# A change to a kernel

A Trainium2 kernel in raw Bass. Each change is traced through the code before it is run; then its result is given, and at the end why.

## The inputs

The reference program's inputs, by name, type and shape:

~~~text
x: float32 [4, 1024, 512]
ctx_1024: float32 [4, 1024, 512]
itok_BxS_8_8191: int32 [4, 1024]
itok_BxS2_1_8191: int32 [4, 1024]
mask_BxSxS2_if1: int32 [4, 1024, 1024]
g_xattn: float32 [1]
g_ffn: float32 [1]
L0_xattn_W_q: float32 [512, 512]
L0_xattn_W_k: float32 [512, 512]
L0_xattn_W_v: float32 [512, 512]
L0_xattn_W_o: float32 [512, 512]
L0_ffn_gamma_light: float32 [512]
L0_ffn_wq_light: float32 [512, 512]
L0_ffn_wkv_light: float32 [512, 1024]
L0_ffn_wo_light: float32 [512, 512]
L0_ffn_q_routing_token: float32 [512]
L0_ffn_kv_routing_token: float32 [512]
L0_ffn_gamma_heavy: float32 [512]
L0_ffn_wq_heavy: float32 [512, 512]
L0_ffn_wkv_heavy: float32 [1024, 512]
L0_ffn_wo_heavy: float32 [512, 512]
~~~

## The kernel

This version passes the check below. Parts that the changes do not touch are left out, as marked.

~~~python
from contextlib import ExitStack
import numpy as np
import concourse.bass as bass
from concourse import mybir
F32 = mybir.dt.float32
F16 = mybir.dt.float16
I32 = mybir.dt.int32
ALU = mybir.AluOpType
ACT = mybir.ActivationFunctionType
AX = mybir.AxisListType
P = 128
B, S, D = 4, 1024, 512
NT = S // P
KT = D // P
XH, XD = 16, D // 16
GH = P // XD
NG = XH // GH
FH, FD = 8, D // 8
HP = FH // 2
NQ = 512
LN_EPS = 1e-5
# ... lines 22 to 35 left out
    def sem(self, name):
        return self.ctx.enter_context(self.nc.semaphore(f"{self.phase}_{name}"))
def prime(eng, *sems):
    for sem in sems:
        eng.sem_inc(sem, 1)
def after(eng, sem, count):
    eng.wait_ge(sem, count + 1)
def alone(eng, passed):
    eng.sem_inc(passed, 1)
class Chain:
    def __init__(self, eng, sem, base=0):
        self.eng, self.sem, self.base, self.n = eng, sem, base, 0
    def mark(self, ins):
        ins.then_inc(self.sem, 1)
        self.n += 1
        return self.base + self.n
    def wait(self):
        self.eng.wait_ge(self.sem, self.base + self.n)
def prepare_weights(nc, t, keep):
    with ExitStack() as ctx:
        m = Memory(nc, ctx, "w")
        natural = m.sb("natural", [P, 6, KT, D])
        turned = m.sb("turned", [P, 6, KT, D])
# ... lines 59 to 76 left out
        def _(sp):
# ... lines 78 to 90 left out
            for i in range(3):
                for g in range(NG):
                    sp.dma_start(t["xattn_wt"][g, i], turned[:, i, :, g * P:(g + 1) * P]).then_inc(stored, 16)
            sp.dma_start(t["xattn_wo_t"], turned[:, 3]).then_inc(stored, 16)
            for hp in range(HP):
                half, at = hp // 2, (hp % 2) * 2 * P
                cols = turned[:, 4 + half, :, at:at + 2 * P].rearrange("p k (h s d) -> p k h s d", h=2, s=2)
                for s in range(2):
                    for h in range(2):
                        sp.dma_start(t["heavy_wt"][hp, 1 + s, :, :, h * FD:(h + 1) * FD],
                                     cols[:, :, h, s]).then_inc(stored, 16)
# ... lines 102 to 105 left out
            sp.wait_ge(stored, 16 * (3 * NG + 1 + HP * 4 + HP + 1))
        @block.gpsimd
        def _(pool):
            nc.gpsimd.memset(keep["ident"][:], 0.0).then_inc(ident_made, 1)
# ... lines 110 to 113 left out
            nc.gpsimd.memset(keep["minus_half"][:], -0.5).then_inc(consts_made, 1)
# ... lines 115 to 124 left out
        def _(act):
# ... lines 126 to 132 left out
            act.activation(keep["gates"][:], gate_in[:], ACT.Tanh).then_inc(gated, 1)
            for n in range(N_TURN):
# ... lines 135 to 137 left out
                if which >= 4:
                    act.activation(dst, tp[:, n % 2].rearrange("p o c -> p (o c)"), ACT.Copy,
                                   scale=gam[:, 1, kt:kt + 1]).then_inc(copied, 1)
# ... lines 141 to 143 left out
        def _(dve):
# ... lines 145 to 151 left out
            for o in range(KT):
                dve.tensor_scalar(natural[:, 0, o], natural[:, 0, o], q_scale[:, o:o + 1], None,
                                  ALU.mult).then_inc(scaled, 1)
            dve.wait_ge(small_loaded, 64)
            for k in range(KT):
                dve.tensor_scalar(wqh[:, k], wqh[:, k], gam[:, 1, k:k + 1], -float(FD) ** -0.5,
                                  ALU.mult, ALU.mult).then_inc(scaled, 1)
                for i in range(3):
                    dve.tensor_scalar(light_w[:, i, k], light_w[:, i, k], gam[:, 0, k:k + 1], None,
                                      ALU.mult).then_inc(scaled, 1)
        @block.tensor
        def _(pe):
# ... lines 164 to 166 left out
            for n in range(N_TURN):
# ... lines 168 to 170 left out
                for o in range(KT):
                    ins = pe.transpose(tp[:, n % 2, o], natural[:, which, o, kt * P:(kt + 1) * P], keep["ident"][:])
                ins.then_inc(transposed, 1)
def cross_attention(nc, t, keep, batches=B):
    with ExitStack() as ctx:
        m = Memory(nc, ctx, "x")
        ctx_t = m.sb("ctx_t", [P, KT, S])
        xn_t = m.sb("xn_t", [P, KT, S])
        dist = m.sb("dist", [P, NT, S])
        prob = m.sb("prob", [P, 3, S])
        prob_t = m.sb("prob_t", [P, 2, GH, NT, 2 * P])
        attn_t = m.sb("attn_t", [P, NG, S])
        w_qk = m.sb("w_qk", [P, 2, KT, P])
        w_v = m.sb("w_v", [P, KT, P])
        part = m.sb("part", [P, 2, S], F16)
        q_stack = m.sb("q_stack", [P, 2, GH, S], F16)
        k_stack = m.sb("k_stack", [P, 2, GH, S], F16)
# ... lines 188 to 193 left out
        den_t = m.sb("den_t", [P, 2 * P])
        stats = m.sb("stats", [P, NT, 6])
        mean_var = m.sb("mean_var", [P, NT, 2])
        small = m.sb("small", [P, 6, NT])
        route = m.sb("route", [P, 2, NT])
# ... lines 199 to 213 stand in the diff
        spare_ps = m.ps("spare_ps", [P, 512])
        x_in, c_in, mask_in, pos_in = m.sem("x_in"), m.sem("c_in"), m.sem("mask_in"), m.sem("pos_in")
        x_again, k_in, out_stored = m.sem("x_again"), m.sem("k_in"), m.sem("out_stored")
        q_in = [m.sem(f"q_in{c}") for c in range(2)]
        w_qk_in, w_v_in, w_o_in = m.sem("w_qk_in"), m.sem("w_v_in"), m.sem("w_o_in")
        dve_did, pool_did = m.sem("dve_did"), m.sem("pool_did")
        turned, turned_out = m.sem("turned"), m.sem("turned_out")
        qk_made, v_made = m.sem("qk_made"), m.sem("v_made")
        high_done, low_done, v_out = m.sem("high_done"), m.sem("low_done"), m.sem("v_out")
        scored, biased, exped = m.sem("scored"), m.sem("biased"), m.sem("exped")
        turn_a, turn_b, out_a, out_b = m.sem("turn_a"), m.sem("turn_b"), m.sem("out_a"), m.sem("out_b")
# ... lines 225 to 231 stand in the diff
        ALL = NG * STEPS
        PER_PAIR = 2 * GH
        GP = STEPS // PER_PAIR
# ... lines 235 to 245 stand in the diff
        ATTEND_AT = {1: (0, 3), 2: (3, 6), 5: (6, NT)}
        def window_of(n, stage):
            for w, at in enumerate(WINDOW_AT):
                first = n - stage
                if first >= 0 and first % PER_PAIR == at:
                    g, pair = divmod(first // PER_PAIR, GP)
                    kind = WINDOWS[2 * pair + w]
                    if kind and (kind[0] == "v" or g + 1 < NG):
# ... lines 254 to 258 left out
        def _(sp):
# ... lines 260 to 263 left out
            def stack_up(b, g, kind, c):
                after(sp, low_done, b * QK_PARTS + qk_part(g, kind, c) + 1)
                cols = slice(0, S) if kind == "k" else slice(c * 512, (c + 1) * 512)
                for r in range(4):
                    for j in range(GH):
                        which = r // 2 if kind == "k" else r % 2
                        stack = k_stack if kind == "k" else q_stack
                        sp.dma_start(stack[r * XD:(r + 1) * XD, g % 2, j, cols],
# ... lines 272 to 277 stand in the diff
                sp.dma_start(xs, t["x"][bass.ds(b, 1)].rearrange("a (t p) d -> p (a t) d", p=P)).then_inc(x_in, 16)
                sp.dma_start(kpos_i, t["itok_BxS2_1_8191"][bass.ds(b, 1)].to_broadcast([P, S])).then_inc(pos_in, 16)
                sp.dma_start(pos_i[:], t["itok_BxS_8_8191"][bass.ds(b, 1)].rearrange("a (t p) -> p (a t)", p=P),
                             allow_slow_non_contiguous=True).then_inc(pos_in, 16)
                sp.dma_start(mask, t["mask_BxSxS2_if1"][bass.ds(b, 1)].rearrange("a (t p) s -> p (a t) s", p=P)
# ... lines 283 to 286 left out
                for g in range(NG):
                    if g + 1 < NG:
                        sp.wait_ge(qk_made, b * QK_PARTS + 4 * g + 4)
                        load_qk(g + 1)
                        sp.wait_ge(v_made, b * V_PARTS + 2 * g + 2)
                        load_v(g + 1)
# ... lines 293 to 320 stand in the diff
                    cols = q % NT * GH
                    nc.gpsimd.tensor_scalar(den[:, q % 2], row_sum[:, cols:cols + GH], 1.0, 1.0,
                                            ALU.add, ALU.mult).then_inc(den_made, 1)
                    after(pool, den_turned, b * NG * NT + max(q - 1, 0))
                    pool.wait_ge(inverted, b * NG * NT + q + 1)
                    alone(pool, passed)
# ... lines 327 to 337 stand in the diff
                        act.wait_ge(turned, b * TURNS + first + i + 1)
                        act.activation(dst[:, :, i * P:(i + 1) * P], turn_ps[:, i % 2], ACT.Copy).then_inc(turned_out, 1)
                def high(g, kind, c, src):
                    act.wait_ge(qk_made, b * QK_PARTS + qk_part(g, kind, c) + 1)
                    if kind == "q" and c == 0:
                        act.wait_ge(k_in, (b * NG + g + 1) * 256)
                    elif kind == "k" and c == 0:
                        if g:
                            for h in range(2):
                                act.wait_ge(q_in[h], (b * NG + g) * 256)
                        else:
                            after(act, scored, b * ALL)
                    act.activation(part[:, 0, c * 512:(c + 1) * 512], src, ACT.Copy).then_inc(high_done, 1)
                def expo(n):
                    after(act, biased, b * ALL + n + 1)
                    s = n % STEPS
                    act.activation(prob[:, n % 3], prob[:, n % 3], ACT.Exp, scale=-1.0, bias=neg_max[:, s:s + 1],
                                   accum_out=row_sum[:, s:s + 1]).then_inc(exped, 1)
                def inverse_out(pair):
                    after(act, den_turned, b * NG * NT + 2 * pair + 2)
                    after(act, normed, b * PAIRS + pair)
                    act.activation(den_t[:], spare_ps[:, 0:2 * P], ACT.Copy).then_inc(den_out, 1)
                turn_out(0, ctx_t)
                turn_out(NT, xn_t)
# ... lines 362 to 367 stand in the diff
                        expo(n + 1)
                    if n % PER_PAIR == 0:
                        after(act, attended, b * PAIRS + max(pair - 1, 0))
                    act.wait_ge(turn_a, b * ALL + n + 1)
                    half = n // GH % 2
                    act.activation(prob_t[:, pair % 2, n % GH, 0:4, half * P:(half + 1) * P], turn_ps[:, 0],
                                   ACT.Copy).then_inc(out_a, 1)
# ... lines 375 to 377 left out
                    if w and w[1] == "v":
                        act.wait_ge(v_made, b * V_PARTS + 2 * w[0] + w[2] + 1)
                        after(act, attended, b * PAIRS + w[0] * GP)
                        act.activation(v_g[:, 4 * w[2]:4 * w[2] + 4], spare_ps[:].rearrange("p (i o) -> p i o", o=P),
                                       ACT.Copy).then_inc(v_out, 1)
# ... lines 383 to 407 stand in the diff
                    dve.tensor_tensor(part[:, 1, cols], src, part[:, 0, cols], ALU.subtract).then_inc(low_done, 1)
                def bias(n):
                    g, s = divmod(n, STEPS)
                    qt, j = divmod(s, GH)
                    after(dve, scored, b * ALL + n + 1)
                    if n >= 3:
                        dve.wait_ge(turn_b, b * ALL + n - 2)
                    alone(dve, passed)
                    dve.tensor_tensor_reduce(out=prob[:, n % 3], in0=dist[:, qt], in1=score_ps[:, n % 2],
                                             scale=keep["slopes"][:, g * GH + j:g * GH + j + 1], scalar=3.0e38,
                                             op0=ALU.add, op1=ALU.min,
                                             accum_out=neg_max[:, s:s + 1]).then_inc(biased, 1)
                def invert(q):
                    dve.wait_ge(den_made, b * NG * NT + q + 1)
                    after(dve, widened, b * NG * NT + max(q - 1, 0))
                    dve.reciprocal(inv[:, q % 2], den[:, q % 2]).then_inc(inverted, 1)
                def norm(pair):
                    g, at = divmod(pair, GP)
                    after(dve, attended, b * PAIRS + pair + 1)
                    after(dve, den_out, b * PAIRS + pair + 1)
# ... lines 428 to 434 stand in the diff
                dve.wait_ge(mask_in, (b + 1) * 16)
                for i in range(NT):
                    done.mark(dve.tensor_scalar(dist[:, i], mask[:, i], 0.0, MASKED, ALU.is_equal, ALU.mult))
                done.wait()
                for i in range(NT):
                    done.mark(dve.scalar_tensor_tensor(dist[:, i], kpos_neg, pos_f[:, i:i + 1], dist[:, i],
                                                       ALU.add, ALU.add))
# ... lines 442 to 449 stand in the diff
                        bias(n + 2)
                    if at == 0:
                        after(dve, attended, b * PAIRS + max(pair - 1, 0))
                    dve.wait_ge(turn_b, b * ALL + n + 1)
                    half = n // GH % 2
                    dve.tensor_copy(prob_t[:, pair % 2, n % GH, 4:8, half * P:(half + 1) * P], turn_ps[:, 1]
                                    ).then_inc(out_b, 1)
                    if n and n % GH == 0:
                        invert(n // GH - 1)
                    if at == 6 and pair:
                        norm(pair - 1)
                    w = window_of(n, 2)
                    if w and w[1] != "v":
# ... lines 463 to 504 stand in the diff
                    if k == KT - 1:
                        ins.then_inc(qk_made, 1)
                def fill(w, stage):
                    g, kind, c = w
                    if stage == 0:
                        if kind == "v":
                            after(pe, low_done, b * QK_PARTS + 4 * g + 4)
                            pe.wait_ge(w_v_in, (b * NG + g + 1) * 16)
                            if c:
                                pe.wait_ge(v_out, b * V_PARTS + 2 * g + 1)
                        else:
                            pe.wait_ge(v_out, b * V_PARTS + 2 * g)
                            after(pe, low_done, b * QK_PARTS + qk_part(g, kind, c))
                            pe.wait_ge(w_qk_in, (b * NG + g + 1) * 16)
                        after(pe, den_out, b * PAIRS + done_pairs[0])
# ... lines 520 to 530 left out
                def score(n):
                    g, s = divmod(n, STEPS)
# ... lines 533 to 535 left out
                    if s == 0:
                        pe.wait_ge(k_in, (b * NG + g + 1) * 256)
                        pe.wait_ge(q_in[0], (b * NG + g + 1) * 256)
                    if s == STEPS // 2:
                        pe.wait_ge(q_in[1], (b * NG + g + 1) * 256)
                    for c in range(2):
                        ins = pe.matmul(score_ps[:, n % 2, c * 512:(c + 1) * 512], q_stack[:, g % 2, j, qt * P:(qt + 1) * P],
                                        k_stack[:, g % 2, j, c * 512:(c + 1) * 512], start=True, stop=True)
                    ins.then_inc(scored, 1)
# ... lines 545 to 550 left out
                def attend(pair, first, last):
# ... lines 552 to 561 left out
                    if last == NT:
                        ins.then_inc(attended, 1)
# ... lines 564 to 567 left out
                pe.wait_ge(dve_did, b * DVE_BATCH + 3 * NT + 1)
                turn_rows(NT, xs)
                after(pe, turned_out, b * TURNS + 2 * NT)
                pe.wait_ge(w_qk_in, (b * NG + 1) * 16)
                after(pe, x1_made, b * NT)
                for n, (kind, c) in enumerate((("k", 0), ("k", 1), ("q", 0), ("q", 1))):
                    for k in range(KT):
                        project(0, kind, c, score_ps[:, n // 2, c * 512:(c + 1) * 512], k)
# ... lines 576 to 579 left out
                for n in range(ALL):
# ... lines 581 to 583 left out
                    for h, (sem, out) in enumerate(((turn_a, out_a), (turn_b, out_b))):
                        after(pe, out, b * ALL + n)
                        for k in range(4):
                            ins = pe.transpose(turn_ps[:, h, k], prob[:, n % 3, (4 * h + k) * P:(4 * h + k + 1) * P],
                                               keep["ident"][:])
# ... lines 589 to 600 left out
                    for stage in range(2):
                        w = window_of(n, stage)
                        if w:
                            fill(w, stage)
                attend(PAIRS - 1, 0, NT)
                turn_inverses(PAIRS - 1)
# ... lines 607 to 623 stand in the diff
        W = D // P
        w_qkv = m.sb("w_qkv", [P, 3, KT, D])
        w_o = m.sb("w_o", [P, KT, D])
        y_t = m.sb("y_t", [P, 2, KT, D])
        x1 = m.sb("x1", [P, 2, W, D])
        qk_t = m.sb("qk_t", [P, 2, 2, KT, D])
# ... lines 630 to 632 left out
        attn_t = m.sb("attn_t", [P, 2, HP, P])
# ... lines 634 to 636 left out
        score_ps = m.ps("score_ps", [P, 2, HP, P])
        turn_ps = m.ps("turn_ps", [P, 2, HP, P])
# ... lines 639 to 641 left out
        G = 2 * B
        s = keep["route_s"][:].rearrange("p w b t -> p (w b) t")
        log_k, minus_a, part_max, s_max = (m.sb(name, [P, G]) for name in ("log_k", "minus_a", "part_max", "s_max"))
        most, most_k, part_sum, log_sum = (m.sb(name, [P, G]) for name in ("most", "most_k", "part_sum", "log_sum"))
        x, e, score_f, rest = (m.sb(name, [P, G, NT]) for name in ("x", "e", "score_f", "rest"))
# ... lines 647 to 649 left out
        hit = m.sb("hit", [P, S])
# ... lines 651 to 653 left out
        CH = NT // 2
        rows = m.sb("rows", [P, 2, CH, D])
# ... lines 656 to 659 left out
        projected, proj_out = m.sem("projected"), m.sem("proj_out")
        scored, topped, shifted, exped = m.sem("scored"), m.sem("topped"), m.sem("shifted"), m.sem("exped")
        summed, inverted, scaled = m.sem("summed"), m.sem("inverted"), m.sem("scaled")
        turned, turned_out, attended, attn_out = m.sem("turned"), m.sem("turned_out"), m.sem("attended"), m.sem("attn_out")
        out_made, result = m.sem("out_made"), m.sem("result")
        dve_did, top_parts, top_all, stepped = m.sem("dve_did"), m.sem("top_parts"), m.sem("top_all"), m.sem("stepped")
# ... lines 666 to 671 left out
        passed = m.sem("passed")
# ... lines 673 to 675 left out
        ALL = 2 * W
# ... lines 677 to 679 left out
        RANKS = {1: 6, 2: 6, 3: 6, 4: 4, 5: 4, 6: 3, 7: 3}
# ... lines 681 to 688 left out
        def batches(eng, body):
# ... lines 690 to 695 left out
        def _(sp):
# ... lines 697 to 713 left out
            def body(b, last):
# ... lines 715 to 717 left out
                else:
# ... lines 719 to 721 left out
                    sp.dma_start(all_scores[:], t["scores"].unsqueeze(0).to_broadcast([P, B * NT, P])).then_inc(scores_in, 16)
                for half in range(2):
# ... lines 724 to 728 left out
                    sp.dma_start(t["mid"][bass.ds(b, 1), half * D:(half + 1) * D]
                                 .rearrange("a (t p) d -> p (a t) d", p=P), x1[:, half]).then_inc(stored[half], 16)
# ... lines 731 to 742 left out
        def _(pool):
            def scale(nw, w):
# ... lines 745 to 748 left out
            def scatter(b):
                pool.wait_ge(ranked, b + 1)
                for i in range(NT):
# ... lines 752 to 754 left out
                    nc.gpsimd.indirect_dma_start(
                        t["q_rows"], bass.IndirectOffsetOnAxis(keep["place"][:, b, i:i + 1], 0),
                        rows[:, c, i % CH], None, bounds_check=B * NQ - 1, oob_is_err=False).then_inc(scattered[c], 16)
# ... lines 758 to 764 left out
            nc.gpsimd.partition_all_reduce(s_max[:], part_max[:], P, bass.bass_isa.ReduceOp.max).then_inc(top_all, 1)
# ... lines 766 to 771 left out
        def _(act):
# ... lines 773 to 783 left out
            def expo(nw, w):
                after(act, shifted, nw + 1)
                act.activation(prob[:, w % 2], prob[:, w % 2], ACT.Exp, scale=float(FD) ** -0.5).then_inc(exped, 1)
            def body(b, last):
                for w in range(ALL):
# ... lines 789 to 806 left out
                    act.activation(prob_t[:, w % 2], turn_ps[:], ACT.Copy).then_inc(turned_out, 1)
# ... lines 808 to 812 left out
                    act.activation(attn_t[:, w % 2], attn_ps[:], ACT.Copy).then_inc(attn_out, 1)
# ... lines 814 to 824 left out
        def _(dve):
            prime(dve, result, shifted)
            def shift(nw, w):
                after(dve, scored, nw + 1)
                dve.reduce_max(top[:, w % 2], heads(score_ps[:]), AX.X).then_inc(topped, 1)
# ... lines 830 to 832 left out
                dve.tensor_tensor(heads(prob[:, w % 2]), heads(score_ps[:]),
                                  top[:, w % 2].unsqueeze(2).to_broadcast([P, FH, P]), ALU.subtract).then_inc(shifted, 1)
# ... lines 835 to 839 left out
            def clip(j):
# ... lines 841 to 845 left out
                step.wait()
# ... lines 847 to 852 left out
            def renew(j):
                dve.wait_ge(r_logged, j + 1)
                dve.wait_ge(stepped, (j + 1) * MARKS)
                dve.tensor_tensor(minus_a[:], log_sum[:], most_k[:], ALU.add).then_inc(renewed, 1)
            own = Chain(dve, dve_did)
            def final_scores():
                dve.wait_ge(renewed, ITERS - 1)
                own.mark(dve.tensor_tensor(x[:], s, wide(minus_a[:]), ALU.subtract))
                own.wait()
                dve.tensor_scalar(x[:], x[:], 0.0, None, ALU.min).then_inc(final_set, 1)
            def factors():
                dve.wait_ge(r_scored, 1)
                own.mark(dve.tensor_scalar(rest[:], score_f[:], -1.0, 1.0, ALU.mult, ALU.add))
                own.wait()
                own.mark(dve.tensor_tensor(keep["factor"][:].rearrange("p w b t -> p (w b) t"), score_f[:], rest[:], ALU.add))
                own.wait()
# ... lines 869 to 873 left out
            def rank_tile(n):
# ... lines 875 to 888 left out
                own.wait()
                if i == NT - 1:
                    own.mark(dve.reduce_sum(rank[:, b], counts[:, b * NT:(b + 1) * NT], AX.X))
                    own.wait()
                    own.mark(dve.tensor_scalar(far[:, b], rank[:, b], float(NQ), float(OUT_OF_RANGE), ALU.is_ge, ALU.mult))
                    own.wait()
                    own.mark(dve.scalar_tensor_tensor(far[:, b], rank[:, b], float(b * NQ), far[:, b], ALU.add, ALU.add))
                    own.wait()
                    dve.tensor_copy(keep["place"][:, b], far[:, b]).then_inc(ranked, 1)
            def body(b, last):
                for w in range(ALL):
# ... lines 900 to 919 left out
                    dve.scalar_tensor_tensor(x1[:, half, w % W], proj_ps[:, 1], keep["gates"][:, 1:2],
                                             x1[:, half, w % W], ALU.mult, ALU.add).then_inc(result, 1)
                    if last and w in RANKS:
                        dve.wait_ge(scores_in, 16)
                        first = sum(RANKS[u] for u in RANKS if u < w)
# ... lines 925 to 932 left out
            own.wait()
# ... lines 934 to 941 left out
        def _(pe):
            prime(pe, projected, scored, attended, turned)
            def project(n, half, i, dst):
# ... lines 945 to 950 left out
                ins.then_inc(projected, 1)
# ... lines 952 to 954 left out
            def score(n, nw, w):
# ... lines 956 to 964 left out
                ins.then_inc(scored, 1)
            def body(b, last):
                for w in range(ALL):
# ... lines 968 to 980 left out
                    elif w == 0:
                        pe.wait_ge(r_scored, 1)
                        pe.transpose(sum_ps[0:B * NT, P:2 * P], score_f[:, 0:B].rearrange("p b t -> p (b t)"),
                                     keep["ident"][:]).then_inc(r_turned, 1)
# ... lines 985 to 988 left out
                    ins.then_inc(turned, 1)
# ... lines 990 to 1000 left out
                    ins.then_inc(attended, 1)
# ... lines 1002 to 1024 left out
def heavy_attention(nc, t, keep):
    with ExitStack() as ctx:
        m = Memory(nc, ctx, "h")
        QT = NQ // P
# ... lines 1029 to 1035 left out
        q_stack = m.sb("q_stack", [P, 2, 2, NQ], F16)
        k_stack = m.sb("k_stack", [P, 2, 2, 2, S], F16)
# ... lines 1038 to 1041 left out
        attn_t = m.sb("attn_t", [P, HP, NQ])
# ... lines 1043 to 1048 left out
        score_ps = m.ps("score_ps", [P, 2, S])
        turn_ps = m.ps("turn_ps", [P, 2, 4, P])
# ... lines 1051 to 1057 left out
        scored, topped, exped = m.sem("scored"), m.sem("topped"), m.sem("exped")
        turn_a, turn_b, out_a, out_b = m.sem("turn_a"), m.sem("turn_b"), m.sem("out_a"), m.sem("out_b")
        inverted, widened, inv_turned, inv_out = (m.sem(n) for n in ("inverted", "widened", "inv_turned", "inv_out"))
        attended, normed, projected, proj_out = (m.sem(n) for n in ("attended", "normed", "projected", "proj_out"))
        passed = m.sem("passed")
        block = ctx.enter_context(nc.Block())
        STEPS = QT * 2
        ALL = HP * STEPS
# ... lines 1066 to 1077 left out
        def _(sp):
# ... lines 1079 to 1082 left out
            def stack_up(b, g):
                after(sp, low_done, b * PARTS + 3 * g + 1)
                for h in range(2):
                    rows = slice(h * FD, (h + 1) * FD)
# ... lines 1087 to 1090 left out
                for h in range(2):
                    rows = slice(h * FD, (h + 1) * FD)
# ... lines 1093 to 1096 left out
            with sp.Fori(0, B) as b:
# ... lines 1098 to 1100 left out
                sp.dma_start(y_t[:], t["yn_t"][bass.ds(b, 1)].rearrange("a p k s -> p (a k) s")).then_inc(y_in, 16)
# ... lines 1102 to 1115 left out
        def _(pool):
            prime(pool, widened)
            with pool.Fori(0, B * HP) as it:
# ... lines 1119 to 1121 left out
                nc.gpsimd.tensor_scalar(inv_wide[:], inv[:].unsqueeze(2).to_broadcast([P, QT * 2, FD]),
                                        1.0, 1.0, ALU.mult, ALU.mult).then_inc(widened, 1)
        @block.scalar
        def _(act):
            prime(act, exped, out_a, inv_out, proj_out)
            with act.Fori(0, B) as b:
# ... lines 1128 to 1134 left out
                def expo(n):
# ... lines 1136 to 1139 left out
                    act.activation(prob[:, n % 3], score_ps[:, n % 2], ACT.Exp, scale=-1.0, bias=neg_max[:, g % 2, s:s + 1],
                                   accum_out=row_sum[:, g % 2, s:s + 1]).then_inc(exped, 1)
# ... lines 1142 to 1145 left out
                for i in range(QT):
                    act.wait_ge(rows_turned, b * QT + i + 1)
                    act.activation(xq_t[:, :, i * P:(i + 1) * P], turn_ps[:, i % 2], ACT.Copy).then_inc(rows_turned_out, 1)
# ... lines 1149 to 1151 left out
                for n in range(ALL):
# ... lines 1153 to 1158 left out
                    act.activation(prob_t[:, g % 2, n % 2, 0:4, s // 2 * P:s // 2 * P + P], turn_ps[:, 0],
                                   ACT.Copy).then_inc(out_a, 1)
# ... lines 1161 to 1166 left out
                for i in range(QT):
                    act.wait_ge(projected, b * QT + i + 1)
                    act.activation(out_rows[:, i], score_ps[:, i % 2, 0:D], ACT.Copy).then_inc(proj_out, 1)
        @block.vector
        def _(dve):
            prime(dve, v_out, out_b, normed, low_done)
            with dve.Fori(0, B) as b:
                def low(g, n, src):
                    dve.wait_ge(high_done, b * PARTS + 3 * g + n + 1)
                    cols = slice(n * 512, (n + 1) * 512)
# ... lines 1177 to 1336 left out
def combine(nc, t, keep):
    with ExitStack() as ctx:
        m = Memory(nc, ctx, "c")
        mid = m.sb("mid", [P, B, NT, D])
# ... lines 1341 to 1388 left out
        keep = {
            "ident": m.sb("ident", [P, P]), "ones": m.sb("ones", [P, P]),
            "before": m.sb("before", [P, P]), "after": m.sb("after", [P, P]),
            "minus_half": m.sb("minus_half", [P, NT]), "slopes": m.sb("slopes", [P, XH]),
            "gates": m.sb("gates", [P, 2]), "route_s": m.sb("route_s", [P, 2, B, NT]),
            "factor": m.sb("factor", [P, 2, B, NT]), "q_gate": m.sb("q_gate", [P, B, NT]),
# ... lines 1395 to 1422 left out
~~~

## The check

Each version is built for the chip and then run in the instruction-level simulator with its race detector on. The run must end, and the outputs must be finite and agree with the reference within bounds. A version can fail by a data race, a semaphore race, a deadlock, NaN or inf, wrong values, a read of memory that it has not written, or a refusal by the build. The simulator fills memory that was never written with NaN and refuses most reads of bytes that still belong to an earlier tile. The race detector takes semaphore waits and drains, with what follows from them, as order. Queue order serves between TensorE's matmuls and transposes, except in the row-tile case below; on another engine it does not order a compute instruction's write after an earlier compute instruction's read, whatever the distance. It also counts as data races, when nothing orders them, two engines on one PSUM bank and 32-partition quadrant, reads included; two matmuls from different row tiles of one tiling mode into one bank and quadrant; and two Pool instructions in which different Q7 cores both read or both write the same 16 partitions, the cores being counted from each operand's start partition. A wait on an engine's compute instruction covers its earlier compute instructions. Most reads of SBUF or PSUM bytes last written under another tensor's name are refused, padding included.

## Change 1, to the kernel above

~~~diff
--- before.py
+++ after.py
@@ -199,15 +199,16 @@
         pos_i = m.sb("pos_i", [P, NT], I32)
         pos_f = m.sb("pos_f", [P, NT])
         flat = prob_t[:].rearrange("p a b c d -> p (a b c d)")
-        xs = flat[:, 0:NT * D].rearrange("p (t d) -> p t d", d=D)
-        cs = flat[:, NT * D:2 * NT * D].rearrange("p (t d) -> p t d", d=D)
-        rest = flat[:, 2 * NT * D:]
-        mask = rest.bitcast(I32).rearrange("p (t s) -> p t s", s=S)
-        junk = rest[:, 0:D]
-        tokens = rest[:, D:3 * D].rearrange("p (w d) -> p w d", d=D)
-        wo_t = rest[:, 3 * D:(3 + KT) * D].rearrange("p (k d) -> p k d", d=D)
+        x_rows, x1_rows, xs, cs = (flat[:, i * NT * D:(i + 1) * NT * D].rearrange("p (t d) -> p t d", d=D)
+                                   for i in range(4))
+        mask = dist[:].bitcast(I32)
         kpos_i = prob[:, 0].bitcast(I32)
         kpos_neg = prob[:, 1]
+        assert NG % 2 == 0
+        wo_t = q_stack[:, 0].rearrange("p j s -> p (j s)").bitcast(F32).rearrange("p (k d) -> p k d", d=D)
+        k_memory = k_stack[:, 0].rearrange("p j s -> p (j s)").bitcast(F32)
+        tokens = k_memory[:, 0:2 * D].rearrange("p (w d) -> p w d", d=D)
+        junk = k_memory[:, 2 * D:3 * D]
         score_ps = m.ps("score_ps", [P, 2, S])
         turn_ps = m.ps("turn_ps", [P, 2, KT, P])
         attn_ps = m.ps("attn_ps", [P, 512])
@@ -225,7 +226,9 @@
         den_made, inverted, widened = m.sem("den_made"), m.sem("inverted"), m.sem("widened")
         den_turned, den_out = m.sem("den_turned"), m.sem("den_out")
         attended, normed = m.sem("attended"), m.sem("normed")
-        projected, x1_made = m.sem("projected"), m.sem("x1_made")
+        projected, x1_made, end_did = m.sem("projected"), m.sem("x1_made"), m.sem("end_did")
+        var_set, var_out, square_set, square_out = (m.sem(n) for n in ("var_set", "var_out", "square_set", "square_out"))
+        rows_ready, settled = m.sem("rows_ready"), m.sem("settled")
         passed = m.sem("passed")
         block = ctx.enter_context(nc.Block())
         STEPS = NT * GH
@@ -235,11 +238,8 @@
         PAIRS = ALL // PER_PAIR
         QK_PARTS = NG * 4
         V_PARTS = NG * 2
-        LN_MARKS = 3 * NT + 1
-        TO_END = LN_MARKS + 2 + 2 * NT
-        TO_SQUARES = TO_END + LN_MARKS + NT + 1
-        DVE_BATCH = TO_SQUARES + 2 * NT + 1 + NT
-        POOL_BATCH = 3
+        DVE_BATCH = 3 * NT + 1 + 2 + 2 * NT
+        END_BATCH = 6 * NT + 1
         TURNS = 3 * NT
         WINDOWS = [("v", 0), ("v", 1), ("k", 0), ("k", 1), None, ("q", 0), ("q", 1), None]
         WINDOW_AT = (3, 6)
@@ -272,6 +272,7 @@
                                      part[j * XD:(j + 1) * XD, which, cols]
                                      ).then_inc(k_in if kind == "k" else q_in[c], 16)
             with sp.Fori(0, batches) as b:
+                after(sp, attended, b * PAIRS)
                 load_qk(0)
                 load_v(0)
                 sp.dma_start(cs, t["ctx_1024"][bass.ds(b, 1)].rearrange("a (t p) d -> p (a t) d", p=P)).then_inc(c_in, 16)
@@ -293,28 +294,24 @@
                         stack_up(b, g + 1, "k", 1)
                         stack_up(b, g + 1, "q", 0)
                         stack_up(b, g + 1, "q", 1)
-                after(sp, attended, (b + 1) * PAIRS)
-                sp.dma_start(xs, t["x"][bass.ds(b, 1)].rearrange("a (t p) d -> p (a t) d", p=P)).then_inc(x_again, 16)
+                after(sp, scored, (b + 1) * ALL - STEPS)
                 sp.dma_start(wo_t, t["xattn_wo_t"]).then_inc(w_o_in, 16)
                 for i, n in enumerate(("L0_ffn_q_routing_token", "L0_ffn_kv_routing_token")):
                     sp.dma_start(tokens[:, i], t[n].rearrange("(a n) -> a n", a=1).to_broadcast([P, D])
                                  ).then_inc(w_o_in, 16)
-                sp.wait_ge(dve_did, (b + 1) * DVE_BATCH)
-                sp.dma_start(t["x1"][bass.ds(b, 1)].rearrange("a (t p) d -> p (a t) d", p=P), cs).then_inc(out_stored, 16)
-                sp.dma_start(t["yn"][bass.ds(b, 1)].rearrange("a (t p) d -> p (a t) d", p=P), xs).then_inc(out_stored, 16)
-                after(sp, turned_out, (b + 1) * TURNS)
-                sp.dma_start(t["yn_t"][bass.ds(b, 1)].rearrange("a p k s -> p (a k) s"), xn_t[:]).then_inc(out_stored, 16)
-                sp.wait_ge(out_stored, (b + 1) * 48)
-                alone(sp, passed)
+                after(sp, attended, (b + 1) * PAIRS - 1)
+                sp.dma_start(x_rows, t["x"][bass.ds(b, 1)].rearrange("a (t p) d -> p (a t) d", p=P)).then_inc(x_again, 16)
         @block.gpsimd
         def _(pool):
             prime(pool, widened)
             with pool.Fori(0, batches) as b:
-                def power(slot, at):
-                    pool.wait_ge(dve_did, b * DVE_BATCH + at)
-                    nc.gpsimd.tensor_tensor(small[:, slot + 1], small[:, slot], keep["minus_half"][:], ALU.pow
-                                            ).then_inc(pool_did, 1)
-                power(0, 2 * NT + 1)
+                def power(slot, cols, out_sem):
+                    nc.gpsimd.tensor_tensor(small[:, slot + 1, cols], small[:, slot, cols], keep["minus_half"][:, cols],
+                                            ALU.pow).then_inc(out_sem, 1)
+                pool.wait_ge(dve_did, b * DVE_BATCH + 2 * NT + 1)
+                power(0, slice(0, NT), pool_did)
+                pool.wait_ge(out_stored, b * 48 + 16)
+                alone(pool, settled)
                 for q in range(NG * NT):
                     pool.wait_ge(exped, b * ALL + (q + 1) * GH)
                     alone(pool, passed)
@@ -327,11 +324,17 @@
                     nc.gpsimd.tensor_scalar(den_wide[:, q % 2],
                                             inv[:, q % 2].unsqueeze(2).to_broadcast([P, GH, XD]), 1.0, 1.0,
                                             ALU.mult, ALU.mult).then_inc(widened, 1)
-                power(2, TO_END + 2 * NT + 1)
-                power(4, TO_SQUARES)
+                for k in range(NT + 1):
+                    if k < NT:
+                        pool.wait_ge(var_set, b * NT + k + 1)
+                        power(2, slice(k, k + 1), var_out)
+                    if k:
+                        pool.wait_ge(square_set, b * NT + k)
+                        power(4, slice(k - 1, k), square_out)
         @block.scalar
         def _(act):
             prime(act, turned_out, out_a, den_out)
+            act.dma_start(den_t[:], t["x"][0, 0:P, 0:2 * P]).then_inc(out_stored, 16)
             with act.Fori(0, batches) as b:
                 def turn_out(first, dst):
                     for i in range(NT):
@@ -362,6 +365,7 @@
                 for n, (kind, c) in enumerate((("k", 0), ("k", 1), ("q", 0), ("q", 1))):
                     high(0, kind, c, score_ps[:, n // 2, c * 512:(c + 1) * 512])
                 expo(0)
+                act.wait_ge(settled, b + 1)
                 for n in range(ALL):
                     pair = n // PER_PAIR
                     if n + 1 < ALL:
@@ -383,25 +387,18 @@
                     elif w:
                         high(*w, spare_ps[:])
                 inverse_out(PAIRS - 1)
-                turn_out(2 * NT, xn_t)
+                turn_out(2 * NT, attn_t)
+                after(act, turned_out, (b + 1) * TURNS)
+                act.dma_start(t["yn_t"][bass.ds(b, 1)].rearrange("a p k s -> p (a k) s"), attn_t[:]).then_inc(out_stored, 16)
+                act.wait_ge(rows_ready, (b + 1) * NT)
+                act.dma_start(t["yn"][bass.ds(b, 1)].rearrange("a (t p) d -> p (a t) d", p=P), x_rows).then_inc(out_stored, 16)
+                after(act, x1_made, (b + 1) * NT)
+                act.dma_start(t["x1"][bass.ds(b, 1)].rearrange("a (t p) d -> p (a t) d", p=P), x1_rows).then_inc(out_stored, 16)
         @block.vector
         def _(dve):
             prime(dve, normed, biased, x1_made, out_b, low_done)
             with dve.Fori(0, batches) as b:
                 done = Chain(dve, dve_did, b * DVE_BATCH)
-                def layer_norm(rows, slot):
-                    for i in range(NT):
-                        done.mark(dve.bn_stats(stats[:, i], rows[:, i]))
-                    done.wait()
-                    alone(dve, passed)
-                    for i in range(NT):
-                        done.mark(dve.bn_aggr(mean_var[:, i], stats[:, i]))
-                    done.wait()
-                    done.mark(dve.tensor_scalar(small[:, slot], mean_var[:, :, 1], LN_EPS, None, ALU.add))
-                    dve.wait_ge(pool_did, b * POOL_BATCH + slot // 2 + 1)
-                    for i in range(NT):
-                        done.mark(dve.tensor_scalar(xs[:, i], rows[:, i], mean_var[:, i, 0:1],
-                                                    small[:, slot + 1, i:i + 1], ALU.subtract, ALU.mult))
                 def low(g, kind, c, src):
                     dve.wait_ge(high_done, b * QK_PARTS + qk_part(g, kind, c) + 1)
                     cols = slice(c * 512, (c + 1) * 512)
@@ -428,7 +425,18 @@
                     dve.tensor_tensor(attn_t[:, g, at * 2 * P:(at + 1) * 2 * P], attn_ps[:, 0:2 * P], den_t[:],
                                       ALU.mult).then_inc(normed, 1)
                 dve.wait_ge(x_in, (b + 1) * 16)
-                layer_norm(xs, 0)
+                for i in range(NT):
+                    done.mark(dve.bn_stats(stats[:, i], xs[:, i]))
+                done.wait()
+                alone(dve, passed)
+                for i in range(NT):
+                    done.mark(dve.bn_aggr(mean_var[:, i], stats[:, i]))
+                done.wait()
+                done.mark(dve.tensor_scalar(small[:, 0], mean_var[:, :, 1], LN_EPS, None, ALU.add))
+                dve.wait_ge(pool_did, b + 1)
+                for i in range(NT):
+                    done.mark(dve.tensor_scalar(xs[:, i], xs[:, i], mean_var[:, i, 0:1], small[:, 1, i:i + 1],
+                                                ALU.subtract, ALU.mult))
                 dve.wait_ge(pos_in, (b + 1) * 32)
                 done.mark(dve.tensor_scalar(kpos_neg, kpos_i, -1.0, None, ALU.mult))
                 done.mark(dve.tensor_copy(pos_f[:], pos_i[:]))
@@ -442,8 +450,10 @@
                 for n, (kind, c) in enumerate((("k", 0), ("k", 1), ("q", 0), ("q", 1))):
                     low(0, kind, c, score_ps[:, n // 2, c * 512:(c + 1) * 512])
                 done.wait()
+                assert done.n == DVE_BATCH
                 bias(0)
                 bias(1)
+                dve.wait_ge(settled, b + 1)
                 for n in range(ALL):
                     pair, at = divmod(n, PER_PAIR)
                     if n + 2 < ALL:
@@ -463,42 +473,64 @@
                         low(*w, spare_ps[:])
                 invert(NG * NT - 1)
                 norm(PAIRS - 1)
+                end = Chain(dve, end_did, b * END_BATCH)
                 dve.wait_ge(x_again, (b + 1) * 16)
-                for i in range(NT):
-                    dve.wait_ge(projected, b * NT + i + 1)
-                    dve.scalar_tensor_tensor(cs[:, i], score_ps[:, i % 2, 0:D], keep["gates"][:, 0:1], xs[:, i],
-                                             ALU.mult, ALU.add).then_inc(x1_made, 1)
-                after(dve, x1_made, (b + 1) * NT)
-                layer_norm(cs, 2)
-                done.wait()
-                for i in range(NT):
-                    done.mark(dve.tensor_tensor_reduce(out=junk, in0=xs[:, i], in1=xs[:, i], scale=1.0, scalar=0.0,
-                                                       op0=ALU.mult, op1=ALU.add, accum_out=mean_var[:, i, 0:1]))
-                    done.wait()
-                done.mark(dve.tensor_scalar(small[:, 4], mean_var[:, :, 0], 1e-24, 1.0 / D, ALU.max, ALU.mult))
                 dve.wait_ge(w_o_in, (b + 1) * 48)
-                for w in range(2):
-                    for i in range(NT):
-                        done.mark(dve.tensor_tensor_reduce(out=junk, in0=xs[:, i], in1=tokens[:, w], scale=1.0,
-                                                           scalar=0.0, op0=ALU.mult, op1=ALU.add,
-                                                           accum_out=route[:, w, i:i + 1]))
-                        done.wait()
-                done.mark(dve.tensor_copy(keep["route_s"][:, :, bass.ds(b, 1), :], route[:].unsqueeze(2)))
-                dve.wait_ge(pool_did, (b + 1) * POOL_BATCH)
-                for i in range(NT):
-                    done.mark(dve.tensor_scalar(xs[:, i], xs[:, i], small[:, 5, i:i + 1], None, ALU.mult))
-                assert done.n == DVE_BATCH
+                for k in range(NT + 2):
+                    new, mid, old = (i if 0 <= i < NT else None for i in (k, k - 1, k - 2))
+                    if new is not None:
+                        dve.wait_ge(projected, b * NT + new + 1)
+                        dve.scalar_tensor_tensor(x1_rows[:, new], score_ps[:, new % 2, 0:D], keep["gates"][:, 0:1],
+                                                 x_rows[:, new], ALU.mult, ALU.add).then_inc(x1_made, 1)
+                    if mid is not None:
+                        dve.wait_ge(var_out, b * NT + mid + 1)
+                        end.mark(dve.tensor_scalar(x_rows[:, mid], x1_rows[:, mid], mean_var[:, mid, 0:1],
+                                                   small[:, 3, mid:mid + 1], ALU.subtract, ALU.mult))
+                    if new is not None:
+                        after(dve, x1_made, b * NT + new + 1)
+                        end.mark(dve.bn_stats(stats[:, new], x1_rows[:, new]))
+                    if mid is not None or new is not None:
+                        end.wait()
+                        alone(dve, passed)
+                    if new is not None:
+                        end.mark(dve.bn_aggr(mean_var[:, new], stats[:, new]))
+                    if mid is not None:
+                        end.mark(dve.tensor_tensor_reduce(out=junk, in0=x_rows[:, mid], in1=x_rows[:, mid], scale=1.0,
+                                                          scalar=0.0, op0=ALU.mult, op1=ALU.add,
+                                                          accum_out=small[:, 0, mid:mid + 1]))
+                    end.wait()
+                    if new is not None:
+                        dve.tensor_scalar(small[:, 2, new:new + 1], mean_var[:, new, 1:2], LN_EPS, None, ALU.add
+                                          ).then_inc(var_set, 1)
+                    if mid is not None:
+                        dve.tensor_scalar(small[:, 4, mid:mid + 1], small[:, 0, mid:mid + 1], 1e-24, 1.0 / D,
+                                          ALU.max, ALU.mult).then_inc(square_set, 1)
+                    if old is not None:
+                        for w in range(2):
+                            end.wait()
+                            alone(dve, passed)
+                            end.mark(dve.tensor_tensor_reduce(out=junk, in0=x_rows[:, old], in1=tokens[:, w], scale=1.0,
+                                                              scalar=0.0, op0=ALU.mult, op1=ALU.add,
+                                                              accum_out=route[:, w, old:old + 1]))
+                        dve.wait_ge(square_out, b * NT + old + 1)
+                        dve.tensor_scalar(x_rows[:, old], x_rows[:, old], small[:, 5, old:old + 1], None, ALU.mult
+                                          ).then_inc(rows_ready, 1)
+                end.wait()
+                end.mark(dve.tensor_copy(keep["route_s"][:, :, bass.ds(b, 1), :], route[:].unsqueeze(2)))
+                assert end.n == END_BATCH
         @block.tensor
         def _(pe):
             prime(pe, scored, attended, den_turned)
             with pe.Fori(0, batches) as b:
+                def turn_row(first, rows, i):
+                    if i >= 2:
+                        after(pe, turned_out, b * TURNS + first + i - 1)
+                    for k in range(KT):
+                        ins = pe.transpose(turn_ps[:, i % 2, k], rows[:, i, k * P:(k + 1) * P], keep["ident"][:])
+                    ins.then_inc(turned, 1)
                 def turn_rows(first, rows):
                     for i in range(NT):
-                        if i >= 2:
-                            after(pe, turned_out, b * TURNS + first + i - 1)
-                        for k in range(KT):
-                            ins = pe.transpose(turn_ps[:, i % 2, k], rows[:, i, k * P:(k + 1) * P], keep["ident"][:])
-                        ins.then_inc(turned, 1)
+                        turn_row(first, rows, i)
                 def project(g, kind, c, out, k):
                     w, src = (1, ctx_t) if kind == "k" else (0, xn_t)
                     ins = pe.matmul(out, w_qk[:, w, k], src[:, k, c * 512:(c + 1) * 512], start=k == 0, stop=k == KT - 1)
@@ -607,17 +639,20 @@
                 after(pe, normed, (b + 1) * PAIRS)
                 after(pe, biased, (b + 1) * ALL)
                 pe.wait_ge(w_o_in, (b + 1) * 48)
-                for i in range(NT):
-                    if i >= 2:
-                        after(pe, x1_made, b * NT + i - 1)
-                    for k in range(KT):
-                        ins = pe.matmul(score_ps[:, i % 2, 0:D], attn_t[:, k, i * P:(i + 1) * P], wo_t[:, k],
-                                        start=k == 0, stop=k == KT - 1)
-                    ins.then_inc(projected, 1)
-                pe.wait_ge(dve_did, (b + 1) * DVE_BATCH)
-                after(pe, out_a, (b + 1) * ALL)
-                after(pe, out_b, (b + 1) * ALL)
-                turn_rows(2 * NT, xs)
+                for i in range(NT + 3):
+                    if i == 3:
+                        after(pe, out_a, (b + 1) * ALL)
+                        after(pe, out_b, (b + 1) * ALL)
+                    if i < NT:
+                        if i >= 2:
+                            after(pe, x1_made, b * NT + i - 1)
+                        for k in range(KT):
+                            ins = pe.matmul(score_ps[:, i % 2, 0:D], attn_t[:, k, i * P:(i + 1) * P], wo_t[:, k],
+                                            start=k == 0, stop=k == KT - 1)
+                        ins.then_inc(projected, 1)
+                    if i >= 3:
+                        pe.wait_ge(rows_ready, b * NT + i - 2)
+                        turn_row(2 * NT, x_rows, i - 3)
 def light_attention_and_route(nc, t, keep):
     with ExitStack() as ctx:
         m = Memory(nc, ctx, "l")
~~~

### Trace

**Step 1. The diff in order.**
- Views: `x_rows, x1_rows, xs, cs` each take a quarter of `prob_t`. `mask` moves onto `dist`, `wo_t` onto `q_stack[:, 0]`, and `tokens` and `junk` onto `k_stack[:, 0]`.
- Semaphores: `end_did`, `var_set`, `var_out`, `square_set`, `square_out`, `rows_ready` and `settled` are added.
- Constants: `DVE_BATCH` shrinks, `END_BATCH` is 49, and `POOL_BATCH` goes.
- SP: the batch head waits `attended`; the tail loads `wo_t`, tokens and `x_rows`. The three stores and `sp.wait_ge(out_stored, (b + 1) * 48)` leave SP.
- Pool: `power` works on column slices, and `settled` is raised after an `out_stored` wait.
- ACT: a load into `den_t` precedes the loop. `yn_t` is built in `attn_t`, and the three stores are issued here.
- DVE: the first layer norm is written inline, and the tail is a pipeline of rows `new`, `mid`, `old`.
- PE: the tail interleaves projections with transposes of `x_rows`.

**Step 2. Sizes of the views.** `prob_t` holds 2·4·8·256 = 16384 fp32 per partition, and four views of 8·512 = 4096 fill it. `x_rows` and `x1_rows` are slot 0; `xs` and `cs` are slot 1. `q_stack[:, 0]` is 4·1024 fp16, or 2048 fp32, exactly `wo_t`. `tokens` (1024) and `junk` (512) fit in the 2048 of `k_memory`. `mask` has the 8·1024 shape of `dist`. No view leaves its tensor or changes the tensor's name.

**Step 3. Can the tail loads overwrite live slots?** `after(sp, scored, (b + 1) * ALL - STEPS)` in batch 0 waits for 97. With one priming increment, that is 96 scores, so groups 0 to 2 are scored. Slot 0 of the stacks was last read by group 2, and group 3 uses slot 1. For `x_rows`, `after(sp, attended, (b + 1) * PAIRS - 1)` waits for 16, which is pairs 0 to 14. Pair 14 is the last user of `prob_t` slot 0. Both loads are ordered.

**Step 4. The batch head.** `after(sp, attended, b * PAIRS)` needs 1 at b = 0, which `prime(pe, scored, attended, den_turned)` supplies. At b = 1 it needs 17, so pair 15 is done and slot 1 is free for `xs` and `cs`. `bias` reads `dist` before the `biased` increment that leads through `exped`, the transposes and the copies to `attended`, so the `mask` load is behind it. Whether PE waits for the previous batch's copies out of `turn_ps` before `cs` is transposed depends on lines 564 to 567, which are left out.

**Step 5. `settled`.** Pool waits `out_stored` at `b * 48 + 16`: 16 at b = 0 from the `den_t` load, and 64 at b = 1 from that load plus three stores. ACT and DVE wait `settled` before their main loops, hence before writing `prob_t`, `den_t` or `attn_t`. Reuse from batch to batch is closed by `act.wait_ge(settled, b + 1)` and its DVE counterpart.

**Step 6. `attn_t` as the `yn_t` buffer.** PE projects row i from `attn_t[:, k, i * P:(i + 1) * P]` at trip i and transposes that row of `x_rows` at trip i + 3. ACT overwrites those columns only after the `turned` increment of the transpose. A wait on that PE instruction covers the earlier matmul. For rows 0 and 1, the `out_a` and `out_b` waits at `i == 3` free `turn_ps`; later rows use `turned_out`.

**Step 7. Counts.** The first DVE part marks 8 + 8 + 1 + 8 + 2 + 8 + 8 = 43, and `DVE_BATCH` is 24 + 1 + 2 + 16 = 43. Each tail row marks normalize, `bn_stats`, `bn_aggr`, the square sum and two routes. Six times eight, plus the copy to `route_s`, is 49, which agrees with the assert.

**Step 8. DVE tail, trip k = 0 (new = 0).** `scalar_tensor_tensor` reads `x_rows[:, 0]`, writes `x1_rows[:, 0]` and increments `x1_made`. `after(dve, x1_made, b * NT + new + 1)` precedes `bn_stats`, and `end.wait()` precedes `bn_aggr` (marks 1 and 2). Another `end.wait()` precedes `small[:, 2, 0:1]`. Pool takes `var_set` and answers `var_out`.

**Step 9. Trip k = 1 (new = 1, mid = 0).** The normalize writes `x_rows[:, 0]`. Its earlier reader was the k = 0 `scalar_tensor_tensor`, covered by the `x1_made` wait. It takes mark 3, `bn_stats` mark 4, then `end.wait()`. `bn_aggr` takes mark 5 and the square sum mark 6, followed by `end.wait()`. `small[:, 4, 0:1]` raises `square_set` to 1, so Pool can set `square_out` to 1 from here on.

**Step 10. Trip k = 2 (old = 0), batch 0.** Marks 7 to 10 come from rows 1 and 2 and are waited. For w = 0: `end.wait()` for 10, then a reduction with `in0=x_rows[:, old]`, mark 11. For w = 1: `end.wait()` for 11, then the second reduction with the same `in0`, mark 12. The next lines are `dve.wait_ge(square_out, b * NT + old + 1)` and `dve.tensor_scalar(x_rows[:, old], x_rows[:, old], small[:, 5, old:old + 1]...)`.

Does anything make that write wait for mark 12? The wait loop stands before each reduction, so no wait for 12 follows the second one. `square_out` 1 follows `square_set` 1 from trip 1, before this reduction was issued, so it says nothing about it. `alone(dve, passed)` only increments, and before the reduction.

The Trainium skill's VectorE page says that the drain after each op is a start-to-start gap and not a data-visibility fence, and the check says that queue order on this engine does not order a write after an earlier read. The read of `x_rows[:, 0]` by mark 12 and the in-place scaling of the same 512 elements are therefore unordered. The removed code had `done.wait()` after every route reduction.

**Step 11. Other trips.** At k = 5 (old = 3) and k = 9 (old = 7) the same two lines follow each other; the next `end.wait()` comes only after the write. The w = 0 read is covered by the wait in w = 1. So eight rows per batch carry this pair, on every schedule.

**Step 12. The last batch's stores.** Pool's wait at b = 3 is 160, which covers batch 2. The final total is 208, and no printed line of this phase waits for it, though the removed SP line waited for every batch. The next phase reuses this SBUF. Whether block exit covers such DMAs is not printed; this is a second, less certain suspicion of a race.

**Step 13. Pool tail.** At k = 0 Pool waits `var_set` 1; at k = 1 it waits `var_set` 2, then `square_set` 1. DVE at k = 1 waits only `var_out` 1 before raising both, and at k = 2 needs `var_out` 2 and `square_out` 1, so no cycle forms.

**Step 14. Weighing.** Sizes, counts and batch-to-batch reuse hold. The unordered read and in-place write of `x_rows[:, old]` is certain and occurs first in batch 0, trip 2. The unawaited last stores come later and rest on unseen behaviour. The forecast is a data race reported on VectorE in the tail of the first batch.

Verdict before the run: it fails with a data race (chance of passing: 6 in 100).

### Result

The version read memory that it had not written, or went out of bounds.

~~~text
RuntimeError: Attempt to read data for sbuf tensor x_attn_t (id: 29) accessed memory that's potentially conflicting with
  - l_counts (line 33, 
~~~

## Trying a fix

Step 12: cut after "line 33,", the message has a read of `x_attn_t` (id 29) meeting `l_counts` of the next phase; it is the last `yn_t` store. ACT must wait for `16 + batches * 48` before leaving. Step 10's read-then-write also needs `end.wait()`.

~~~diff
--- before.py
+++ after.py
@@ -395,4 +395,5 @@
                 after(act, x1_made, (b + 1) * NT)
                 act.dma_start(t["x1"][bass.ds(b, 1)].rearrange("a (t p) d -> p (a t) d", p=P), x1_rows).then_inc(out_stored, 16)
+            act.wait_ge(out_stored, batches * 48 + 16)
         @block.vector
         def _(dve):
@@ -513,4 +514,5 @@
                                                               scalar=0.0, op0=ALU.mult, op1=ALU.add,
                                                               accum_out=route[:, w, old:old + 1]))
+                        end.wait()
                         dve.wait_ge(square_out, b * NT + old + 1)
                         dve.tensor_scalar(x_rows[:, old], x_rows[:, old], small[:, 5, old:old + 1], None, ALU.mult
~~~

One load and three stores in each of four batches make 208, so the new wait ends exactly when all have landed, and no later increment follows it. The added `end.wait()` covers the second reduction's read of `x_rows[:, old]` and adds no mark, so `END_BATCH` stays 49. Neither wait closes a cycle. The risk left is a race in left-out lines, such as the hand-over of `turn_ps` between batches, which the early stop could have hidden. Chance of passing: 80 in 100.

The patched version passed the check.

The run confirms that the reported fault is cured; the patched version was not run on a chip. The ACT wait keeps ACT in the phase until the last stores have landed, as the removed line did on SP. That the other engines are held at the block's exit until then is not printed; the removed SP wait leaned on the same thing. The check's sentence on a write after an earlier read asks for the step 10 wait, but no run shows the need, and no message names the pair. It adds order beyond the reported fault, holding the scaling behind the second reduction.

## Why change 1 failed

The rule that decides is the check's refusal of bytes last written under another tensor's name. Before the change, `sp.wait_ge(out_stored, (b + 1) * 48)` awaited the stores of every batch, the last included, inside the loop.

On a chip nothing would order the store's read before the new write. The Trainium skill's DMA page gives only the completion semaphore as an author's ordering, so `yn_t` could be stored wrong; not run.

The trace in hindsight. Step 12 reached the real place and counted it correctly, 160 against 208, but called it "less certain" and named a data race. The removed SP wait and the check's sentence on bytes last written under another tensor's name pointed to a refused read. Nothing printed lets block exit stand in for a DMA's completion wait.

Step 10 was ranked first. Its counts are right, and by the check's sentence on a write after an earlier read the pair is unordered in the failing version. What was false is the forecast in step 14 and the verdict, a data race reported in the tail of the first batch: the run was refused at a read of `x_attn_t`, and no run reported the pair. The patched version orders the pair, so its pass does not decide whether the check would have reported it. Nor does it settle anything about the chip: the stale cases measured on the VectorE page that step 10 cites are reads after writes, not this order.

Step 5 is too wide where it says that DVE waits `settled` before writing `prob_t`: the first layer norm writes `xs`, in slot 1 of `prob_t`, before that wait. The stores of `x_rows` and `x1_rows` read slot 0, and the `yn_t` store reads `attn_t`, so no fault follows from it.

To carry over. When a change turns a wait for DMA stores at the end of each batch into one in the next batch, count the last batch's increments and find the wait that covers them before the phase's SBUF is reused.
